# A change to a kernel

A Trainium2 kernel in raw Bass. Each change is traced through the code before it is run; then its result is given, and at the end why.

## The inputs

From the reference program:

~~~python
kernel_name = 'mk_conv_preact_d1_conv_nhwc512_f459be'
_drawn_inputs = setup_inputs
def setup_inputs(seed: int = 0):
    np.random.seed(seed)
    _w = jnp.asarray
    def _rec_inputs():
        import jax
        import jax.numpy as jnp
        _gk = jax.random.key(seed)
        x = -0.000125 + 0.9999 * jax.random.normal(jax.random.fold_in(_gk, 1), (16, 64, 64, 512), jnp.float32)
        return x
    x = _rec_inputs()
    def _L0_conv_setup():
        import jax, jax.numpy as jnp
        import numpy as np
        B, H, W, C = (16, 64, 64, 512)
        C2 = C // 2
        LN_EPS = 0.001
        key = jax.random.key(seed)
        ks = jax.random.split(key, 8)
        s = 0.02
        return {'x': jax.random.normal(ks[0], (B, H, W, C), dtype=jnp.float32), 'ch_wv_w': jax.random.normal(ks[1], (C, C2), dtype=jnp.float32) * s, 'ch_wv_b': jnp.zeros((C2,), jnp.float32), 'ch_wq_w': jax.random.normal(ks[2], (C, 1), dtype=jnp.float32) * s, 'ch_wq_b': jnp.zeros((1,), jnp.float32), 'ch_wz_w': jax.random.normal(ks[3], (C2, C), dtype=jnp.float32) * s, 'ch_wz_b': jnp.zeros((C,), jnp.float32), 'ln_gamma': jnp.ones((C,), jnp.float32), 'ln_beta': jnp.zeros((C,), jnp.float32), 'sp_wv_w': jax.random.normal(ks[4], (C, C2), dtype=jnp.float32) * s, 'sp_wv_b': jnp.zeros((C2,), jnp.float32), 'sp_wq_w': jax.random.normal(ks[5], (C, C2), dtype=jnp.float32) * s, 'sp_wq_b': jnp.zeros((C2,), jnp.float32)}
    _L0_conv_all = _L0_conv_setup()
    _L0_conv_in = {k: v for k, v in _L0_conv_all.items() if k in ('ch_wv_w', 'ch_wv_b', 'ch_wq_w', 'ch_wq_b', 'ch_wz_w', 'ch_wz_b', 'ln_gamma', 'ln_beta', 'sp_wv_w', 'sp_wv_b', 'sp_wq_w', 'sp_wq_b', )}
    del _L0_conv_all
    return {
        "x": x,
        "L0_conv_ch_wv_w": _L0_conv_in["ch_wv_w"],
        "L0_conv_ch_wv_b": _L0_conv_in["ch_wv_b"],
        "L0_conv_ch_wq_w": _L0_conv_in["ch_wq_w"],
        "L0_conv_ch_wq_b": _L0_conv_in["ch_wq_b"],
        "L0_conv_ch_wz_w": _L0_conv_in["ch_wz_w"],
        "L0_conv_ch_wz_b": _L0_conv_in["ch_wz_b"],
        "L0_conv_ln_gamma": _L0_conv_in["ln_gamma"],
        "L0_conv_ln_beta": _L0_conv_in["ln_beta"],
        "L0_conv_sp_wv_w": _L0_conv_in["sp_wv_w"],
        "L0_conv_sp_wv_b": _L0_conv_in["sp_wv_b"],
        "L0_conv_sp_wq_w": _L0_conv_in["sp_wq_w"],
        "L0_conv_sp_wq_b": _L0_conv_in["sp_wq_b"],
    }
def setup_inputs(seed=0):
    import zlib
    import numpy as np
    out = dict(_drawn_inputs(seed))
    spreads = {'L0_conv_ch_wv_b': (0.0, 1.134),
     'L0_conv_ch_wz_b': (0.0, 0.345),
     'L0_conv_ln_gamma': (1.0, 0.6),
     'L0_conv_ln_beta': (0.0, 0.8),
     'L0_conv_sp_wv_b': (0.0, 2.0),
     'L0_conv_sp_wq_b': (0.0, 2.0)}
    factors = {'L0_conv_ch_wv_w': 8.0,
     'L0_conv_ch_wq_w': 8.0,
     'L0_conv_sp_wv_w': 25.089,
     'L0_conv_sp_wq_w': 64.0}
    for name, (base, spread) in spreads.items():
        noise = np.random.default_rng([zlib.crc32(name.encode()), seed]).standard_normal(out[name].shape)
        drawn = base * np.exp(spread * noise) if base else spread * noise
        out[name] = jnp.asarray(drawn.astype(out[name].dtype))
    for name, factor in factors.items():
        out[name] = (out[name] * factor).astype(out[name].dtype)
    return out
~~~

## The kernel

This version passes the check below. Parts that the changes do not touch are left out, as marked.

~~~python
from contextlib import ExitStack
import concourse.bass as bass
from concourse import mybir
F32 = mybir.dt.float32
BF16 = mybir.dt.bfloat16
ALU = mybir.AluOpType
ACT = mybir.ActivationFunctionType
AX = mybir.AxisListType
P = 128
IMAGES, TOKENS, C = 16, 64 * 64, 512
TILES = TOKENS // P
J = C // P
D = C // 2
H = D // P
GROUP = 16
BLOCK = 64
# ... lines 17 to 19 left out
QUADS = TILES // QUAD
CHUNKS = TILES // CHUNK
PART = 16
PARTS = (0, PART, TILES)
SHARED = 6
DVE_DOTS = TILES - SHARED
STRIPS = 4
SW = P // STRIPS
GN_EPS, LN_EPS = 1e-5, 1e-3
EVENTS = (
# ... lines 30 to 38 stand in the diff
class Image:
    def __init__(self, b, slot, use):
        self.b, self.slot, self.use = b, slot, use
    def at(self, count, n):
        return self.b * count + n
def comes(value):
    return not isinstance(value, int) or value > 0
def image(i, off):
    return Image(i * 2 + off, off % 2, i + off // 2)
def build(nc, x, w, out):
    ctx = ExitStack()
    with ctx:
        def sb(name, shape, dt=F32):
            return ctx.enter_context(nc.sbuf_tensor(name, shape, dt))
        def sem(name):
            return ctx.enter_context(nc.semaphore(name))
        xs = sb("xs", [P, 2, TILES, C])
        stage = sb("stage", [P, 2, CHUNK, C])
        shiftb = sb("shiftb", [P, 4, C])
        q_junk = sb("q_junk", [P, 2, C], BF16)
        t_junk = sb("t_junk", [P, 2, C], BF16)
        partial = sb("partial", [P, C])
        diag = sb("diag", [P, J, P])
        u_row = sb("u_row", [P, 2, C])
        w_row = sb("w_row", [P, 2, C])
        wvz = sb("wvz", [P, J, C])
# ... lines 65 to 67 left out
        wv2t = sb("wv2t", [P, H, C])
        ident = sb("ident", [P, P])
        ident_block = sb("ident_block", [P, BLOCK])
        ones = sb("ones", [P, P])
        block16 = sb("block16", [P, P])
        sel = sb("sel", [P, 2])
        wq_col = sb("wq_col", [P, J])
        bv_col = sb("bv_col", [P, H])
# ... lines 76 to 78 left out
        bv2_col = sb("bv2_col", [P, H])
# ... lines 80 to 90 left out
        qdot = sb("qdot", [P, TILES])
        logit = sb("logit", [P, TILES])
# ... lines 93 to 101 left out
        prob = sb("prob", [P, TILES])
# ... lines 103 to 106 left out
        pool_y = sb("pool_y", [P, J])
# ... lines 108 to 118 left out
        zden = sb("zden", [P, J])
        cw = sb("cw", [P, J])
        ucol = sb("ucol", [P, J])
        wcol = sb("wcol", [P, J])
        ycent = sb("ycent", [P, J])
        ymean = sb("ymean", [P, J])
        qrow = sb("qrow", [1, D])
        qmax = sb("qmax", [1, 1])
# ... lines 127 to 136 stand in the diff
        tden = sb("tden", [P, TILES])
        gate = sb("gate", [P, 2, TILES])
        halves = sb("halves", [P, J])
        def bank(name):
            return ctx.enter_context(nc.psum_tensor(name, [P, C], F32))
        gram_ps = bank("gram_ps")
        sum_ps = bank("sum_ps")
        weighted_ps = bank("weighted_ps")
        wq_ps = bank("wq_ps")
        v_ps = bank("v_ps")
        small = bank("small")
        part_ps = (weighted_ps, wq_ps)
        part_sums = (diag[:].rearrange("p j c -> p (j c)"), partial[:])
        w_diag = partial[:].rearrange("p (j c) -> p j c", c=P)
        gain_ps = [bank("gain0"), bank("gain1")]
        ev = {name: sem(name) for name in EVENTS + PART_EVENTS}
# ... lines 153 to 174 left out
        added = sem("added")
# ... lines 176 to 178 left out
        wv_t = stage[:, 0, 0:H, :]
        wz = stage[:, 0, H:2 * H, :]
        block = ctx.enter_context(nc.Block())
        def phases(engine, phase):
# ... lines 183 to 186 left out
            last = IMAGES - 1
            phase(image(last // 2, 0), image(last // 2, 1), None)
        LAST = image((IMAGES - 1) // 2, 1)
        @block.sync
        def _(sp):
            def load(img, q):
                tiles = slice(q * QUAD, (q + 1) * QUAD)
                if not (isinstance(img.b, int) and img.b < 2):
                    sp.wait_ge(scaled, img.at(TILES, QUAD * (q + 1) - 2 * TILES))
                sp.dma_start(xs[:, img.slot, tiles, :],
                             xv[bass.ds(img.b, 1), :, tiles, :].rearrange("o p t c -> (o p) t c")
                             ).then_inc(loaded[img.slot][q], 16)
            def store(img, k):
                sp.wait_ge(added, img.at(TILES, (k + 1) * CHUNK))
                sp.dma_start(ov[bass.ds(img.b, 1), :, k * CHUNK:(k + 1) * CHUNK, :].rearrange("o p t c -> (o p) t c"),
                             stage[:, k % 2, :, :]).then_inc(stored[k % 2], 16)
            def phase(prev, cur, nxt):
                def loads(lo, hi):
                    if nxt:
                        for q in range(lo, hi):
                            load(nxt, q)
                def stores(lo, hi):
# ... lines 209 to 216 stand in the diff
                stores(3, 4)
            for dst, src in ((wq_col, w["ch_wq_w"]), (bv_col, w["ch_wv_b"]), (bz_col, w["ch_wz_b"]),
                             (gamma, w["ln_gamma"]), (beta, w["ln_beta"]), (bv2_col, w["sp_wv_b"]),
                             (bq2_row, w["sp_wq_b"].rearrange("(o d) -> o d", o=1)),
                             (bq, w["ch_wq_b"].rearrange("(o d) -> o d", o=1).to_broadcast([P, 1]))):
                sp.dma_start(dst[:], src).then_inc(vectors_in, 16)
            for q in range(QUADS):
# ... lines 224 to 227 left out
            sp.dma_start(wv2t[:], w["sp_wv_w_t"].rearrange("(h p) c -> p h c", p=P)).then_inc(spatial_in, 16)
            phases(sp, phase)
            for k in range(CHUNKS):
                store(LAST, k)
# ... lines 232 to 234 left out
        def _(pool):
            nc.gpsimd.memset(ident[:], 0.0).then_inc(made, 1)
            nc.gpsimd.memset(ones[:], 1.0).then_inc(made, 1)
            nc.gpsimd.memset(block16[:], 1.0 / GROUP).then_inc(made, 1)
            nc.gpsimd.memset(sel[:, 0:1], 1.0 / (SW * TOKENS)).then_inc(made, 1)
            nc.gpsimd.memset(sel[:, 1:2], 1.0 / SW).then_inc(made, 1)
# ... lines 241 to 243 left out
            nc.gpsimd.affine_select(out=ident[:], in_=ident[:], compare_op=ALU.not_equal, fill=1.0, base=0,
                                    pattern=[[-1, P]], channel_multiplier=1).then_inc(made, 1)
            blocks = block16[:].rearrange("p (g e) -> p g e", e=GROUP)
            nc.gpsimd.affine_select(out=blocks, in_=blocks, compare_op=ALU.is_ge, fill=0.0, base=0,
# ... lines 248 to 250 left out
            nc.gpsimd.affine_select(out=blocks, in_=blocks, compare_op=ALU.is_ge, fill=0.0, base=GROUP - 1,
                                    pattern=[[GROUP, P // GROUP], [0, GROUP]], channel_multiplier=-1
                                    ).then_inc(made, 1)
            def add(img, lo, hi):
                for t in range(lo, hi):
                    pool.wait_ge(scaled, img.at(TILES, t + 1))
                    pool.wait_ge(gain_done, img.at(TILES, t + 1))
                    dst = stage[:, t // CHUNK % 2, t % CHUNK, :]
                    nc.gpsimd.tensor_tensor(dst, dst, shiftb[:, t % 4, :], ALU.add).then_inc(added, 1)
# ... lines 260 to 270 stand in the diff
                nc.gpsimd.tensor_tensor(rs[:, img.slot, :], var[:], halves[:], ALU.pow).then_inc(ev["rs"], 1)
            def layer_power(img):
                pool.wait_ge(ev["z_var"], img.b + 1)
# ... lines 274 to 293 stand in the diff
                for t in range(lo, hi):
                    s = gate[:, img.slot, t:t + 1]
                    if t % CHUNK == 0:
                        act.wait_ge(gate_done, img.at(CHUNKS, t // CHUNK + 1))
                    if comes(img.at(TILES, t - 3)):
                        act.wait_ge(added, img.at(TILES, t - 3))
                    nc.scalar.activation(shiftb[:, t % 4, :], w_row[:, img.slot, :], ACT.Copy, scale=s)
                    if comes(img.at(TILES, t - 1)):
                        act.wait_ge(scaled, img.at(TILES, t - 1))
                    nc.scalar.activation(gain_ps[t % 2][:], u_row[:, img.slot, :], ACT.Identity, scale=s,
                                         bias=1.0).then_inc(gain_done, 1)
# ... lines 305 to 311 stand in the diff
                act.wait_ge(ev["max_neg"], cur.at(2, h + 1))
                c = slice(PARTS[h], PARTS[h + 1])
                nc.scalar.activation(prob[:, c], logit[:, c], ACT.Exp, bias=neg_max[:, h:h + 1],
                                     accum_out=mass[:, h:h + 1]).then_inc(ev["probs"], 1)
            def sums_out(cur, h):
                act.wait_ge(ev["weighted_ps"], cur.at(2, h + 1))
                nc.scalar.activation(part_sums[h], part_ps[h][:], ACT.Copy).then_inc(ev["weighted"], 1)
            def gate_exps(img, k):
                act.wait_ge(t_dotted, img.at(TILES, (k + 1) * CHUNK))
                c = slice(k * CHUNK, (k + 1) * CHUNK)
                nc.scalar.activation(texp[:, c], tdot[:, c], ACT.Exp, scale=-1.0, bias=shift[:]
                                     ).then_inc(gate_exp, 1)
            def stats(img):
# ... lines 325 to 337 stand in the diff
                sums_out(cur, 0)
                probs(cur, 1)
                act.wait_ge(ev["max_lower"], cur.b + 1)
                nc.scalar.activation(factor[:], neg_max[:], ACT.Exp, scale=-1.0, bias=neg_all[:]
# ... lines 342 to 382 stand in the diff
        def _(pe):
            pe.wait_ge(made, CONSTS + 1)
            def gram(img, lo, hi):
                for t in range(lo, hi):
                    if t % QUAD == 0:
                        pe.wait_ge(loaded[img.slot][t // QUAD], img.use * 16 + 16)
                    if t == 0:
# ... lines 390 to 393 left out
                    tile = xs[:, img.slot, t, :]
                    s = (t % STRIPS) * SW
                    nc.tensor.matmul(sum_ps[s:s + SW, :], ones[:, 0:SW], tile, start=t < STRIPS,
                                     stop=t >= TILES - STRIPS)
                    for j in range(J):
                        for e in range(SIDES):
                            cols = tile[:, j * P + e * BLOCK:j * P + (e + 1) * BLOCK]
                            last = nc.tensor.matmul(gram_ps[e * BLOCK:(e + 1) * BLOCK, j * BLOCK:(j + 1) * BLOCK],
                                                    cols, cols, start=t == 0 and j == 0,
                                                    stop=t == TILES - 1 and j == J - 1, skip_group_check=True)
                    if t == TILES - 1:
                        last.then_inc(ev["stat_ps"], 1)
            def row(dst, column_diag):
                return nc.tensor.matmul(dst[:], ones[:], column_diag.rearrange("p j c -> p (j c)"),
                                        start=True, stop=True)
            def pool_part(cur, h):
                pe.wait_ge(ev["weighted"], cur.at(2, h + 1))
                for j in range(J):
                    last = nc.tensor.matmul(part_ps[h][:, j:j + 1], part_sums[h][:, j * P:(j + 1) * P],
                                            sel[:, 1:2], start=True, stop=True)
                last.then_inc(ev["pooled_ps"], 1)
            def stats(img):
                pe.wait_ge(ev["sum_copied"], img.b + 1)
                for j in range(J):
                    last = nc.tensor.matmul(small[:, j:j + 1], partial[:, j * P:(j + 1) * P], sel[:, 0:1],
                                            start=True, stop=True)
                last.then_inc(ev["stat_group_ps"], 1)
                pe.wait_ge(ev["stat_mean"], img.b + 1)
                pe.wait_ge(ev["square_col"], img.b + 1)
                nc.tensor.matmul(small[:, 8:8 + 2 * J], block16[:], stat[:, img.slot, :], start=True,
                                        stop=True).then_inc(ev["stat_group"], 1)
                pe.wait_ge(ev["mwq_col"], img.b + 1)
                nc.tensor.matmul(small[:, 16:17], ones[:], mwq_sum[:], start=True, stop=True)
                pe.wait_ge(ev["wq_diag"], img.b + 1)
                row(wq_ps, diag[:]).then_inc(ev["wq_row"], 1)
            def softmax(cur, h, fill):
# ... lines 430 to 441 stand in the diff
                if h == 1:
                    nc.tensor.matmul(small[:, 62:64], ones[:], mass[:], start=True, stop=True
                                     ).then_inc(ev["mass_ps"], 1)
                lo, hi = PARTS[h], PARTS[h + 1]
                for t in range(lo, hi):
                    s = (t % STRIPS) * SW
                    last = nc.tensor.matmul(part_ps[h][s:s + SW, :], prob[:, t:t + 1].to_broadcast([P, SW]),
                                            xs[:, cur.slot, t, :], start=t < lo + STRIPS, stop=t >= hi - STRIPS)
                last.then_inc(ev["weighted_ps"], 1)
            def columns(dst, weight, rhs, blocks, depth):
                for o in range(blocks):
                    for i in range(depth):
                        last = nc.tensor.matmul(dst[:, o:o + 1], weight[:, i, o * P:(o + 1) * P], rhs[:, i:i + 1],
# ... lines 455 to 469 stand in the diff
                    last = nc.tensor.matmul(small[0:1, D:2 * D], ymean[:, j:j + 1], wq2[:, j, :], start=j == 0,
                                            stop=j == J - 1)
                last.then_inc(ev["q_ps"], 1)
                pe.wait_ge(ev["u_diag"], cur.b + 1)
                row(weighted_ps, diag[:]).then_inc(ev["u_ps"], 1)
                pe.wait_ge(ev["w_diag"], cur.b + 1)
                row(wq_ps, w_diag).then_inc(ev["w_ps"], 1)
                pe.wait_ge(ev["q_inv"], cur.b + 1)
                for h in range(H):
                    last = nc.tensor.matmul(small[:, 40 + h:41 + h], qrow[:, h * P:(h + 1) * P], ainv[:],
# ... lines 480 to 503 stand in the diff
            stats(image(0, 0))
            pe.wait_ge(weights_in, 16 * 2)
            pe.wait_ge(vectors_in, 16 * 8)
            for j in range(J):
                if j >= 2:
                    pe.wait_ge(product, j - 1)
                for h in range(H):
                    last = nc.tensor.matmul(gain_ps[j % 2][:], wv_t[:, h, j * P:(j + 1) * P], wz[:, h, :],
                                            start=h == 0, stop=h == H - 1)
                last.then_inc(product_ps, 1)
            columns(small[:, 52:52 + J], wz, bv_col, J, H).then_inc(bias_ps, 1)
            pe.wait_ge(bias, 2)
            nc.tensor.matmul(small[:, 56:57], ones[:], bvz_sum[:], start=True, stop=True).then_inc(bias_ps, 1)
# ... lines 517 to 519 left out
        def _(dve):
# ... lines 521 to 523 left out
            v.tensor_scalar(bq_part[:], bq[:], 1.0 / P, None, ALU.mult).then_inc(bq_parted, 1)
# ... lines 525 to 528 left out
            def dots(img, lo, hi, row_ps, dst, junk, dotted, count):
                for t in range(lo, hi):
                    if comes(img.at(count, t - 1)):
                        dve.wait_ge(dotted, img.at(count, t - 1))
                    v.tensor_tensor_reduce(out=junk[:, t % 2, :], in0=xs[:, img.slot, t, :], in1=row_ps[:],
                                           scale=1.0, scalar=0.0, op0=ALU.mult, op1=ALU.add,
                                           accum_out=dst[:, t:t + 1]).then_inc(dotted, 1)
            def q_dots(img, lo, hi):
                dots(img, lo, hi, wq_ps, qdot, q_junk, q_dotted, DVE_DOTS)
            def gate_dots(img, lo, hi):
                dots(img, lo, hi, v_ps, tdot, t_junk, t_dotted, TILES)
            def gates(img, k):
                c = slice(k * CHUNK, (k + 1) * CHUNK)
                dve.wait_ge(gate_exp, img.at(CHUNKS, k + 1))
                v.tensor_scalar(tden[:, c], texp[:, c], 1.0, None, ALU.add).then_inc(gate_den, 1)
                dve.wait_ge(gate_den, img.at(CHUNKS, k + 1))
                v.reciprocal(gate[:, img.slot, c], tden[:, c]).then_inc(gate_done, 1)
            def scale(img, lo, hi):
                for t in range(lo, hi):
                    k, r = t // CHUNK, t % CHUNK
                    if r == 0:
                        if comes(img.at(16 * CHUNKS // 2, 16 * (k // 2))):
                            dve.wait_ge(stored[k % 2], img.at(16 * CHUNKS // 2, 16 * (k // 2)))
                    dve.wait_ge(gain_done, img.at(TILES, t + 1))
                    v.tensor_tensor(stage[:, k % 2, r, :], xs[:, img.slot, t, :], gain_ps[t % 2][:],
                                    ALU.mult).then_inc(scaled, 1)
            def part_max(img, h):
                c = slice(PARTS[h], PARTS[h + 1])
                dve.wait_ge(q_dotted, img.at(DVE_DOTS, min(PARTS[h + 1], DVE_DOTS)))
                if h == 1:
                    dve.wait_ge(q_summed, img.at(SHARED, SHARED))
                v.tensor_scalar(logit[:, c], qdot[:, c], small[:, 16:17], None, ALU.add, ALU.max,
                                accum_out=lmax[:, h:h + 1]).then_inc(ev["logits_max"], 1)
                dve.wait_ge(ev["logits_max"], img.at(2, h + 1))
            def whole_max(img, h):
                dve.wait_ge(ev["max_t"], img.at(2, h + 1))
                v.tensor_reduce(one_max[:], small[0:1, P:2 * P], AX.X, ALU.max).then_inc(ev["max_one"], 1)
            def lower_max(img, h):
                dve.wait_ge(ev["max_ps"], img.at(2, h + 1))
                v.tensor_copy(neg_max[:, h:h + 1], small[:, 60:61]).then_inc(ev["max_neg"], 1)
            def diagonal(dst, column, name):
                ins = v.tensor_tensor(dst, ident[:].unsqueeze(1).to_broadcast([P, J, P]),
                                      column.unsqueeze(2).to_broadcast([P, J, P]), ALU.mult)
                ins.then_inc(ev[name], 1)
            def stats(img, cur):
                def fill(dot, tile):
                    if cur:
                        gate_dots(cur, dot[0], dot[1])
                        scale(cur, tile[0], tile[1])
                dve.wait_ge(ev["stat_ps"], img.b + 1)
                for j in range(J):
                    last = v.tensor_tensor_reduce(out=diag[:, j, 0:BLOCK],
                                                  in0=gram_ps[:, j * BLOCK:(j + 1) * BLOCK], in1=ident_block[:],
                                                  scale=1.0 / TOKENS, scalar=0.0, op0=ALU.mult, op1=ALU.add,
# ... lines 583 to 592 stand in the diff
                dve.wait_ge(ev["stat_group_sb"], img.b + 1)
                v.tensor_tensor(m2[:], g[:, 0:J], g[:, 0:J], ALU.mult).then_inc(ev["stat_m2"], 1)
                dve.wait_ge(ev["stat_m2"], img.b + 1)
# ... lines 596 to 602 stand in the diff
                diagonal(diag[:], wqs[:], "wq_diag")
# ... lines 604 to 610 stand in the diff
                        scale(prev, lo, hi)
                def dots_prev(lo, hi):
                    if prev:
# ... lines 614 to 627 stand in the diff
                whole_max(cur, 0)
                q_dots(cur, PART + 2, PART + 4)
# ... lines 630 to 663 stand in the diff
                                       in1=pool_a[:], op0=ALU.mult, op1=ALU.add).then_inc(ev["pooled_n"], 1)
# ... lines 665 to 692 stand in the diff
                v.reciprocal(cw[:], zden[:]).then_inc(ev["cw"], 1)
                dve.wait_ge(ev["cw"], cur.b + 1)
                v.tensor_tensor(ucol[:], cw[:], r, ALU.mult).then_inc(ev["u"], 1)
                dve.wait_ge(ev["u"], cur.b + 1)
                v.tensor_tensor(ymean[:], ycent[:], ucol[:], ALU.mult).then_inc(ev["y_mean"], 1)
# ... lines 698 to 749 stand in the diff
                v.tensor_reduce(wvz_sum[:, j:j + 1], gain_ps[j % 2][:], AX.X, ALU.add).then_inc(product_sum, 1)
                dve.wait_ge(product_sum, j + 1)
                v.tensor_scalar(wvz_mean[:, j:j + 1], wvz_sum[:, j:j + 1], 1.0 / C, None, ALU.mult
                                ).then_inc(product_mean, 1)
                dve.wait_ge(product_mean, j + 1)
                v.tensor_scalar(wvz[:, j, :], gain_ps[j % 2][:], wvz_mean[:, j:j + 1], None, ALU.subtract
                                ).then_inc(product, 1)
            dve.wait_ge(bias_ps, 1)
            v.tensor_tensor(bvz[:], small[:, 52:52 + J], bz_col[:], ALU.add).then_inc(bias, 1)
            dve.wait_ge(bias, 1)
            v.tensor_reduce(bvz_sum[:], bvz[:], AX.X, ALU.add).then_inc(bias, 1)
            dve.wait_ge(bias_ps, 2)
            v.tensor_scalar(bvz_mean[:], small[:, 56:57], 1.0 / C, None, ALU.mult).then_inc(bias, 1)
            dve.wait_ge(bias, 3)
# ... lines 764 to 774 stand in the diff
    import numpy as np
    import concourse.bacc as bacc
    from concourse.bass_utils import run_bass_kernel_spmd as run
    nc = bacc.Bacc("TRN2", target_bir_lowering=False, num_devices=1)
    arrays = {"x": np.ascontiguousarray(inputs["x"])}
    for name in ("ch_wv_b", "ch_wq_w", "ch_wq_b", "ch_wz_w", "ch_wz_b", "ln_gamma", "ln_beta",
                 "sp_wv_b", "sp_wq_w", "sp_wq_b"):
# ... lines 782 to 791 left out
~~~

## The check

Each version is built for the chip and then run in the instruction-level simulator with its race detector on. The run must end, and the outputs must be finite and agree with the reference within bounds. A version can fail by a data race, a semaphore race, a deadlock, NaN or inf, wrong values, a read of memory that it has not written, or a refusal by the build. The simulator fills memory that was never written with NaN and refuses most reads of bytes that still belong to an earlier tile. The race detector takes semaphore waits and drains, with what follows from them, as order. Queue order serves between TensorE's matmuls and transposes, except in the row-tile case below; on another engine it does not order a compute instruction's write after an earlier compute instruction's read, whatever the distance. It also counts as data races, when nothing orders them, two engines on one PSUM bank and 32-partition quadrant, reads included; two matmuls from different row tiles of one tiling mode into one bank and quadrant; and two Pool instructions in which different Q7 cores both read or both write the same 16 partitions, the cores being counted from each operand's start partition. A wait on an engine's compute instruction covers its earlier compute instructions. Most reads of SBUF or PSUM bytes last written under another tensor's name are refused, padding included.

## Change 1, to the kernel above

~~~diff
--- before.py
+++ after.py
@@ -30,9 +30,9 @@
     "sum_copied", "square_col", "stat_ps", "stat_mean", "stat_group_ps", "stat_group", "stat_group_sb", "stat_m2",
     "stat_var", "rs", "wq_col", "mwq_col", "wq_diag", "wq_row", "wq_copied",
     "max_lower", "factor", "mass_ps", "mass_sum", "mass_inv", "part_weight", "pooled_a", "pooled_n", "pooled",
-    "z_ps", "z", "z_sq", "z_var_ps", "z_var", "z_rstd", "z_gamma", "z_beta", "z_exp", "z_den", "cw", "u", "w",
-    "y_cent", "y_mean", "q_ps", "q_row", "q_max", "q_exp", "q_inv", "a_ps", "a", "k_ps", "v_col",
-    "shift_a", "shift_b", "shift_ps", "shift", "v_diag", "v_row", "u_diag", "u_ps", "u_row", "w_diag", "w_ps",
+    "z_row_ps", "z_row", "z_ps", "z", "z_sq", "z_var_ps", "z_var", "z_rstd", "z_gamma", "z_beta", "z_exp", "z_den", "cw", "u", "w",
+    "y_cent", "y_mean", "q_ps", "q_row", "q_max", "q_exp", "q_inv", "a_ps", "a", "k_ps", "a_bias",
+    "shift", "v_row", "u_diag", "u_ps", "u_row", "w_diag", "w_ps",
     "w_row",
 )
 PART_EVENTS = ("logits_max", "max_t", "max_one", "max_ps", "max_neg", "probs", "weighted_ps", "weighted", "pooled_ps")
@@ -127,10 +127,7 @@
         asum = sb("asum", [1, 1])
         ainv = sb("ainv", [1, 1])
         acol = sb("acol", [P, H])
-        kcol = sb("kcol", [P, J])
-        terms = sb("terms", [P, J])
-        vm = sb("vm", [P, 1])
-        vm_ab = sb("vm_ab", [P, 1])
+        a_bias = sb("a_bias", [P, 1])
         shift = sb("shift", [P, 1])
         tdot = sb("tdot", [P, TILES])
         texp = sb("texp", [P, TILES])
@@ -209,8 +206,10 @@
                     if prev:
                         for k in range(lo, hi):
                             store(prev, k)
-                loads(0, 4)
-                stores(0, 2)
+                loads(0, 3)
+                stores(0, 1)
+                loads(3, 4)
+                stores(1, 2)
                 loads(4, 6)
                 stores(2, 3)
                 loads(6, 8)
@@ -260,11 +259,11 @@
             def products(img, prev):
                 pool.wait_ge(ev["wq_copied"], img.b + 1)
                 if prev:
-                    pool.wait_ge(added, prev.at(TILES, 16))
+                    pool.wait_ge(added, prev.at(TILES, 14))
                 for n in range(SHARED):
                     if comes(img.at(SHARED, n - 1)):
                         pool.wait_ge(q_summed, img.at(SHARED, n - 1))
-                    nc.gpsimd.tensor_tensor(shiftb[:, 2 + n % 2, :], xs[:, img.slot, DVE_DOTS + n, :], partial[:],
+                    nc.gpsimd.tensor_tensor(shiftb[:, n % 2, :], xs[:, img.slot, DVE_DOTS + n, :], partial[:],
                                             ALU.mult).then_inc(q_product, 1)
             def group_power(img):
                 pool.wait_ge(ev["stat_var"], img.b + 1)
@@ -274,20 +273,20 @@
                 nc.gpsimd.tensor_tensor(zrstd[:], zvar[:], halves[:, 0:1], ALU.pow).then_inc(ev["z_rstd"], 1)
             def phase(prev, cur, nxt):
                 if prev:
-                    add(prev, 8, 16)
+                    add(prev, 7, 14)
                 products(cur, prev)
                 if prev:
-                    add(prev, 16, 23)
+                    add(prev, 14, 18)
                 layer_power(cur)
                 if prev:
-                    add(prev, 23, 32)
-                add(cur, 0, 5)
+                    add(prev, 18, 32)
+                add(cur, 0, 2)
                 if nxt:
                     group_power(nxt)
-                add(cur, 5, 8)
+                add(cur, 2, 7)
             group_power(image(0, 0))
             phases(pool, phase)
-            add(LAST, 8, 32)
+            add(LAST, 7, 32)
         @block.scalar
         def _(act):
             def gains(img, lo, hi):
@@ -305,7 +304,7 @@
             def product_sums(img, lo, hi):
                 for n in range(lo, hi):
                     act.wait_ge(q_product, img.at(SHARED, n + 1))
-                    part = shiftb[:, 2 + n % 2, :]
+                    part = shiftb[:, n % 2, :]
                     nc.scalar.activation(part, part, ACT.Copy, accum_out=qdot[:, DVE_DOTS + n:DVE_DOTS + n + 1]
                                          ).then_inc(q_summed, 1)
             def probs(cur, h):
@@ -325,13 +324,10 @@
                 act.wait_ge(ev["stat_ps"], img.b + 1)
                 nc.scalar.activation(partial[:], sum_ps[:], ACT.Copy).then_inc(ev["sum_copied"], 1)
             def phase(prev, cur, nxt):
-                if prev:
-                    gate_exps(prev, 2)
-                    gains(prev, 8, 9)
                 act.wait_ge(ev["wq_row"], cur.b + 1)
                 nc.scalar.activation(partial[:], wq_ps[:], ACT.Copy).then_inc(ev["wq_copied"], 1)
                 if prev:
-                    gains(prev, 9, 18)
+                    gains(prev, 8, 16)
                 product_sums(cur, 0, 3)
                 probs(cur, 0)
                 product_sums(cur, 3, SHARED)
@@ -342,41 +338,41 @@
                                      ).then_inc(ev["factor"], 1)
                 if prev:
                     act.wait_ge(q_summed, cur.at(SHARED, SHARED))
-                    gains(prev, 18, 20)
+                    gate_exps(prev, 2)
                 sums_out(cur, 1)
                 if prev:
-                    gains(prev, 20, 24)
-                    gate_exps(prev, 3)
-                    gains(prev, 24, 26)
+                    gains(prev, 16, 18)
+                act.wait_ge(ev["z_row_ps"], cur.b + 1)
+                nc.scalar.activation(partial[:], weighted_ps[:], ACT.Copy).then_inc(ev["z_row"], 1)
+                if prev:
+                    gains(prev, 18, 21)
                 act.wait_ge(ev["z_beta"], cur.b + 1)
                 nc.scalar.activation(zexp[:], zbet[:], ACT.Exp, scale=-1.0).then_inc(ev["z_exp"], 1)
                 if prev:
-                    gains(prev, 26, 28)
+                    gains(prev, 21, 24)
                 act.wait_ge(ev["q_max"], cur.b + 1)
                 nc.scalar.activation(qrow[:], qrow[:], ACT.Exp, bias=qmax[:], accum_out=asum[:]
                                      ).then_inc(ev["q_exp"], 1)
-                if prev:
-                    gains(prev, 28, 29)
                 act.wait_ge(ev["u_ps"], cur.b + 1)
                 nc.scalar.activation(u_row[:, cur.slot, :], weighted_ps[:], ACT.Copy).then_inc(ev["u_row"], 1)
-                if prev:
-                    gains(prev, 29, 30)
                 act.wait_ge(ev["w_ps"], cur.b + 1)
                 nc.scalar.activation(w_row[:, cur.slot, :], wq_ps[:], ACT.Copy).then_inc(ev["w_row"], 1)
                 if prev:
-                    gains(prev, 30, 32)
+                    gate_exps(prev, 3)
+                    gains(prev, 24, 32)
                 act.wait_ge(ev["shift"], cur.b + 1)
                 gate_exps(cur, 0)
-                gains(cur, 0, 2)
-                gate_exps(cur, 1)
-                gains(cur, 2, 5)
+                gains(cur, 0, 3)
                 if nxt:
                     stats(nxt)
-                gains(cur, 5, 8)
+                gains(cur, 3, 6)
+                gate_exps(cur, 1)
+                gains(cur, 6, 8)
             stats(image(0, 0))
             phases(act, phase)
+            gains(LAST, 8, 12)
             gate_exps(LAST, 2)
-            gains(LAST, 8, 15)
+            gains(LAST, 12, 15)
             gate_exps(LAST, 3)
             gains(LAST, 15, 32)
         @block.tensor
@@ -430,12 +426,12 @@
                 pe.wait_ge(ev["logits_max"], cur.at(2, h + 1))
                 nc.tensor.transpose(small[0:1, P:2 * P], lmax[:, h:h + 1], ident[:]).then_inc(ev["max_t"], 1)
                 if h == 0:
-                    fill(11, 12)
+                    fill(8, 9)
                 pe.wait_ge(ev["max_one"], cur.at(2, h + 1))
                 nc.tensor.matmul(small[:, 60:61], neg_row[:], one_max[:], start=True, stop=True
                                  ).then_inc(ev["max_ps"], 1)
                 if h == 0:
-                    fill(12, 13)
+                    fill(9, 10)
                 else:
                     pool_part(cur, 0)
                 pe.wait_ge(ev["probs"], cur.at(2, h + 1))
@@ -455,15 +451,24 @@
                                                 start=i == 0, stop=i == depth - 1)
                 return last
             def channel(cur, fill):
-                fill(14, 15)
+                fill(10, 11)
                 pool_part(cur, 1)
-                fill(15, 16)
                 pe.wait_ge(ev["pooled"], cur.b + 1)
-                columns(small[:, 28:28 + J], wvz, pool_y, J, J).then_inc(ev["z_ps"], 1)
+                for i in range(J):
+                    last = nc.tensor.matmul(weighted_ps[i * SW:(i + 1) * SW, :],
+                                            pool_y[:, i:i + 1].to_broadcast([P, SW]), wvz[:, i, :],
+                                            start=True, stop=True)
+                last.then_inc(ev["z_row_ps"], 1)
+                fill(11, 12)
+                pe.wait_ge(ev["z_row"], cur.b + 1)
+                for j in range(J):
+                    last = nc.tensor.matmul(small[:, 28 + j:29 + j], partial[:, j * P:(j + 1) * P], sel[:, 1:2],
+                                            start=True, stop=True)
+                last.then_inc(ev["z_ps"], 1)
                 pe.wait_ge(ev["z_sq"], cur.b + 1)
                 nc.tensor.matmul(small[:, 36:37], ones[:], zsq[:], start=True, stop=True
                                  ).then_inc(ev["z_var_ps"], 1)
-                fill(16, 17)
+                fill(12, 14)
             def spatial(cur, fill):
                 pe.wait_ge(ev["y_mean"], cur.b + 1)
                 for j in range(J):
@@ -480,24 +485,23 @@
                                             start=True, stop=True)
                 last.then_inc(ev["a_ps"], 1)
                 pe.wait_ge(ev["a"], cur.b + 1)
-                columns(small[:, 44:44 + J], wv2t, acol, J, H).then_inc(ev["k_ps"], 1)
-                fill(17, 18)
-                pe.wait_ge(ev["v_diag"], cur.b + 1)
-                row(v_ps, diag[:]).then_inc(ev["v_row"], 1)
-                pe.wait_ge(ev["shift_b"], cur.b + 1)
-                nc.tensor.matmul(small[:, 48:49], ones[:], vm_ab[:], start=True, stop=True
-                                 ).then_inc(ev["shift_ps"], 1)
+                for h in range(H):
+                    nc.tensor.matmul(v_ps[:], acol[:, h:h + 1].to_broadcast([P, P]), wv2t[:, h, :], start=h == 0,
+                                     stop=h == H - 1)
+                for h in range(H):
+                    last = nc.tensor.matmul(small[:, 48:49], acol[:, h:h + 1].to_broadcast([P, P]),
+                                            bv2_col[:, h:h + 1], start=h == 0, stop=h == H - 1)
+                last.then_inc(ev["k_ps"], 1)
             def phase(prev, cur, nxt):
                 def fill(lo, hi):
                     if nxt:
                         gram(nxt, lo, hi)
-                fill(0, 11)
+                fill(0, 8)
                 softmax(cur, 0, fill)
-                fill(13, 14)
                 softmax(cur, 1, fill)
                 channel(cur, fill)
                 spatial(cur, fill)
-                fill(18, TILES)
+                fill(14, TILES)
                 if nxt:
                     stats(nxt)
             gram(image(0, 0), 0, TILES)
@@ -583,10 +587,10 @@
                                                   accum_out=stat[:, img.slot, J + j:J + j + 1])
                 last.then_inc(ev["square_col"], 1)
                 dve.wait_ge(ev["square_col"], img.b + 1)
-                fill((19, 20), (4, 5))
+                fill((13, 14), (2, 2))
                 dve.wait_ge(ev["stat_group_ps"], img.b + 1)
                 v.tensor_copy(stat[:, img.slot, 0:J], small[:, 0:J]).then_inc(ev["stat_mean"], 1)
-                fill((20, 21), (5, 5))
+                fill((14, 14), (2, 3))
                 dve.wait_ge(ev["stat_group"], img.b + 1)
                 g = gstat[:, img.slot, :]
                 v.tensor_copy(g, small[:, 8:8 + 2 * J]).then_inc(ev["stat_group_sb"], 1)
@@ -596,7 +600,7 @@
                 v.scalar_tensor_tensor(out=var[:], in0=g[:, J:2 * J], scalar=GN_EPS, in1=m2[:], op0=ALU.add,
                                             op1=ALU.subtract).then_inc(ev["stat_var"], 1)
                 dve.wait_ge(ev["stat_var"], img.b + 1)
-                fill((21, 22), (5, 6))
+                fill((14, 15), (3, 4))
                 dve.wait_ge(ev["rs"], img.b + 1)
                 v.tensor_tensor(wqs[:], wq_col[:], rs[:, img.slot, :], ALU.mult).then_inc(ev["wq_col"], 1)
                 dve.wait_ge(ev["wq_col"], img.b + 1)
@@ -604,7 +608,7 @@
                 v.tensor_tensor_reduce(out=mwq[:], in0=g[:, 0:J], in1=wqs[:], scale=-1.0, scalar=bq_part[:],
                                        op0=ALU.mult, op1=ALU.add, accum_out=mwq_sum[:]
                                        ).then_inc(ev["mwq_col"], 1)
-                fill((22, 24), (6, 8))
+                fill((15, 16), (4, 7))
             def phase(prev, cur, nxt):
                 def fill_prev(lo, hi):
                     if prev:
@@ -614,14 +618,13 @@
                         gate_dots(prev, lo, hi)
                 m = gstat[:, cur.slot, 0:J]
                 r = rs[:, cur.slot, :]
-                fill_prev(8, 9)
                 dve.wait_ge(ev["wq_copied"], cur.b + 1)
                 q_dots(cur, 0, 1)
                 if prev:
-                    gates(prev, 2)
-                for n in range(1, 8):
-                    q_dots(cur, n, n + 1)
-                    fill_prev(8 + n, 9 + n)
+                    gates(prev, 1)
+                for n in range(7):
+                    fill_prev(7 + n, 8 + n)
+                    q_dots(cur, 1 + n, 2 + n)
                 q_dots(cur, 8, PART)
                 part_max(cur, 0)
                 q_dots(cur, PART, PART + 2)
@@ -630,34 +633,37 @@
                 lower_max(cur, 0)
                 q_dots(cur, PART + 4, DVE_DOTS)
                 part_max(cur, 1)
-                dots_prev(24, 25)
+                dots_prev(16, 17)
                 whole_max(cur, 1)
-                dots_prev(25, 26)
+                dots_prev(17, 18)
                 lower_max(cur, 1)
-                fill_prev(16, 17)
+                dots_prev(18, 19)
                 dve.wait_ge(ev["max_neg"], cur.at(2, 2))
                 v.tensor_tensor(neg_all[:], neg_max[:, 0:1], neg_max[:, 1:2], ALU.min
                                 ).then_inc(ev["max_lower"], 1)
-                dots_prev(26, 27)
-                fill_prev(17, 18)
+                fill_prev(14, 15)
+                dots_prev(19, 20)
                 dve.wait_ge(ev["factor"], cur.b + 1)
                 dve.wait_ge(ev["mass_ps"], cur.b + 1)
                 v.tensor_tensor_reduce(out=mass_junk[:], in0=small[:, 62:64], in1=factor[:], scale=1.0, scalar=0.0,
                                        op0=ALU.mult, op1=ALU.add, accum_out=mass_sum[:]
                                        ).then_inc(ev["mass_sum"], 1)
-                dots_prev(27, 28)
+                dots_prev(20, 21)
                 dve.wait_ge(ev["mass_sum"], cur.b + 1)
                 v.reciprocal(inv_mass[:], mass_sum[:]).then_inc(ev["mass_inv"], 1)
-                fill_prev(18, 19)
+                dots_prev(21, 22)
                 dve.wait_ge(ev["mass_inv"], cur.b + 1)
                 v.tensor_scalar(part_weight[:], factor[:], inv_mass[:], None, ALU.mult
                                 ).then_inc(ev["part_weight"], 1)
-                dots_prev(28, 29)
+                dots_prev(22, 24)
                 dve.wait_ge(ev["part_weight"], cur.b + 1)
                 dve.wait_ge(ev["pooled_ps"], cur.at(2, 1))
                 v.scalar_tensor_tensor(out=pool_a[:], in0=part_ps[0][:, 0:J], scalar=part_weight[:, 0:1], in1=m,
                                        op0=ALU.mult, op1=ALU.subtract).then_inc(ev["pooled_a"], 1)
-                fill_prev(19, 20)
+                fill_prev(15, 16)
+                dots_prev(24, 25)
+                if prev:
+                    gates(prev, 2)
                 dve.wait_ge(ev["pooled_ps"], cur.at(2, 2))
                 dve.wait_ge(ev["pooled_a"], cur.b + 1)
                 v.scalar_tensor_tensor(out=pool_n[:], in0=part_ps[1][:, 0:J], scalar=part_weight[:, 1:2],
@@ -665,28 +671,25 @@
                 dve.wait_ge(ev["pooled_n"], cur.b + 1)
                 v.tensor_tensor(pool_y[:], pool_n[:], r, ALU.mult).then_inc(ev["pooled"], 1)
                 v.tensor_tensor(ycent[:], stat[:, cur.slot, 0:J], m, ALU.subtract).then_inc(ev["y_cent"], 1)
-                dots_prev(29, 30)
-                fill_prev(20, 21)
-                dots_prev(30, 31)
-                fill_prev(21, 22)
-                dots_prev(31, 32)
-                fill_prev(22, 23)
+                dots_prev(25, 26)
+                fill_prev(16, 17)
+                dots_prev(26, 27)
+                fill_prev(17, 18)
                 dve.wait_ge(ev["z_ps"], cur.b + 1)
                 v.tensor_tensor(zcent[:], small[:, 28:28 + J], bvz[:], ALU.add).then_inc(ev["z"], 1)
                 dve.wait_ge(ev["z"], cur.b + 1)
                 v.tensor_tensor_reduce(out=zjunk[:], in0=zcent[:], in1=zcent[:], scale=1.0 / C, scalar=0.0,
                                        op0=ALU.mult, op1=ALU.add, accum_out=zsq[:]).then_inc(ev["z_sq"], 1)
                 v.tensor_tensor(zgam[:], zcent[:], gamma[:], ALU.mult).then_inc(ev["z_gamma"], 1)
-                if prev:
-                    gates(prev, 3)
+                dots_prev(27, 28)
                 dve.wait_ge(ev["z_var_ps"], cur.b + 1)
                 v.tensor_scalar(zvar[:], small[:, 36:37], LN_EPS, None, ALU.add).then_inc(ev["z_var"], 1)
-                fill_prev(23, 24)
+                fill_prev(18, 19)
                 dve.wait_ge(ev["z_gamma"], cur.b + 1)
                 dve.wait_ge(ev["z_rstd"], cur.b + 1)
                 v.scalar_tensor_tensor(out=zbet[:], in0=zgam[:], scalar=zrstd[:], in1=beta[:], op0=ALU.mult,
                                        op1=ALU.add).then_inc(ev["z_beta"], 1)
-                fill_prev(24, 25)
+                dots_prev(28, 29)
                 dve.wait_ge(ev["z_exp"], cur.b + 1)
                 v.tensor_scalar(zden[:], zexp[:], 1.0, None, ALU.add).then_inc(ev["z_den"], 1)
                 dve.wait_ge(ev["z_den"], cur.b + 1)
@@ -698,52 +701,50 @@
                 diagonal(diag[:], ucol[:], "u_diag")
                 v.scalar_tensor_tensor(out=wcol[:], in0=ucol[:], scalar=-1.0, in1=m, op0=ALU.mult,
                                        op1=ALU.mult).then_inc(ev["w"], 1)
-                fill_prev(25, 26)
+                fill_prev(19, 20)
                 dve.wait_ge(ev["w"], cur.b + 1)
                 diagonal(w_diag, wcol[:], "w_diag")
+                dots_prev(29, 30)
+                fill_prev(20, 21)
                 dve.wait_ge(ev["q_ps"], cur.b + 1)
                 v.tensor_tensor(qrow[:], small[0:1, D:2 * D], bq2_row[:], ALU.add).then_inc(ev["q_row"], 1)
                 dve.wait_ge(ev["q_row"], cur.b + 1)
                 v.tensor_reduce(qmax[:], qrow[:], AX.X, ALU.max, negate=True).then_inc(ev["q_max"], 1)
-                fill_prev(26, 27)
+                dots_prev(30, 32)
                 dve.wait_ge(ev["q_exp"], cur.b + 1)
                 v.reciprocal(ainv[:], asum[:]).then_inc(ev["q_inv"], 1)
-                fill_prev(27, 28)
+                fill_prev(21, 22)
                 dve.wait_ge(ev["a_ps"], cur.b + 1)
                 v.tensor_copy(acol[:], small[:, 40:40 + H]).then_inc(ev["a"], 1)
                 dve.wait_ge(ev["a"], cur.b + 1)
-                fill_prev(28, 30)
+                fill_prev(22, 24)
+                if prev:
+                    gates(prev, 3)
                 dve.wait_ge(ev["k_ps"], cur.b + 1)
-                v.tensor_tensor(kcol[:], small[:, 44:44 + J], ucol[:], ALU.mult).then_inc(ev["v_col"], 1)
-                dve.wait_ge(ev["v_col"], cur.b + 1)
-                dve.wait_ge(ev["u_ps"], cur.b + 1)
-                diagonal(diag[:], kcol[:], "v_diag")
-                v.tensor_tensor_reduce(out=terms[:], in0=kcol[:], in1=m, scale=1.0, scalar=0.0, op0=ALU.mult,
-                                       op1=ALU.add, accum_out=vm[:]).then_inc(ev["shift_a"], 1)
-                dve.wait_ge(ev["shift_a"], cur.b + 1)
-                v.tensor_tensor_reduce(out=terms[:, 0:H], in0=acol[:], in1=bv2_col[:], scale=-1.0, scalar=vm[:],
-                                       op0=ALU.mult, op1=ALU.add, accum_out=vm_ab[:]
-                                       ).then_inc(ev["shift_b"], 1)
-                fill_prev(30, 32)
+                v.tensor_scalar(a_bias[:], small[:, 48:49], -1.0, None, ALU.mult).then_inc(ev["a_bias"], 1)
+                fill_prev(24, 25)
+                dve.wait_ge(ev["a_bias"], cur.b + 1)
+                dve.wait_ge(ev["w_row"], cur.b + 1)
+                v.tensor_tensor_reduce(out=q_junk[:, 0, :], in0=v_ps[:], in1=w_row[:, cur.slot, :], scale=-1.0,
+                                       scalar=a_bias[:], op0=ALU.mult, op1=ALU.add, accum_out=shift[:]
+                                       ).then_inc(ev["shift"], 1)
+                dve.wait_ge(ev["u_row"], cur.b + 1)
+                v.tensor_tensor(v_ps[:], v_ps[:], u_row[:, cur.slot, :], ALU.mult).then_inc(ev["v_row"], 1)
+                fill_prev(25, 26)
                 dve.wait_ge(ev["v_row"], cur.b + 1)
-                gate_dots(cur, 0, 4)
-                dve.wait_ge(ev["shift_ps"], cur.b + 1)
-                v.tensor_copy(shift[:], small[:, 48:49]).then_inc(ev["shift"], 1)
-                gate_dots(cur, 4, 12)
+                for n in range(6):
+                    gate_dots(cur, n, 1 + n)
+                    fill_prev(26 + n, 27 + n)
+                gate_dots(cur, 6, 12)
                 gates(cur, 0)
-                gate_dots(cur, 12, 16)
                 scale(cur, 0, 1)
-                gate_dots(cur, 16, 17)
+                gate_dots(cur, 12, 13)
                 scale(cur, 1, 2)
-                gates(cur, 1)
-                for n in range(2):
-                    gate_dots(cur, 17 + n, 18 + n)
-                    scale(cur, 2 + n, 3 + n)
                 if nxt:
                     stats(nxt, cur)
                 else:
-                    gate_dots(cur, 19, 24)
-                    scale(cur, 4, 8)
+                    gate_dots(cur, 13, 16)
+                    scale(cur, 2, 7)
             stats(image(0, 0), None)
             for j in range(J):
                 dve.wait_ge(product_ps, j + 1)
@@ -764,11 +765,14 @@
             v.tensor_scalar(bvz[:], bvz[:], bvz_mean[:], None, ALU.subtract).then_inc(bias, 1)
             dve.wait_ge(bias, 4)
             phases(dve, phase)
-            gate_dots(LAST, 24, 28)
+            gates(LAST, 1)
+            gate_dots(LAST, 16, 20)
+            scale(LAST, 7, 9)
+            gate_dots(LAST, 20, 24)
+            scale(LAST, 9, 12)
             gates(LAST, 2)
-            scale(LAST, 8, 10)
-            gate_dots(LAST, 28, 32)
-            scale(LAST, 10, 14)
+            gate_dots(LAST, 24, 32)
+            scale(LAST, 12, 14)
             gates(LAST, 3)
             scale(LAST, 14, 32)
 def kernel(**inputs):
~~~

### Trace

1. The diff, hunk by hunk.
- Events: z_row_ps, z_row and a_bias are added; v_col, shift_a, shift_b, shift_ps and v_diag go.
- Buffers: kcol, terms, vm and vm_ab go; a_bias [P,1] is added.
- SP: loads and stores are interleaved differently.
- Pool: products move from shiftb slots 2,3 to 0,1, and the add ranges change.
- ACT: product_sums uses slots 0,1; gains and gate_exps are regrouped; a copy weighted_ps -> partial is added.
- PE: gram fills are regrouped; z is formed as strips in weighted_ps, then folded into small[:, 28:32]; v_ps and small[:, 48:49] come straight from acol.
- DVE: dots and scales are regrouped; shift is a reduce over v_ps and w_row; v_ps is multiplied in place by u_row.
- Tail for LAST is regrouped.

2. Shiftb slots. Does a product overwrite a live shift row? Pool waits `added, prev.at(TILES, 14)`, so tiles 0 to 13 are consumed, including t=12 (slot 0) and t=13 (slot 1). ACT runs `gains(prev, 8, 16)` first, where t=14 and t=15 use slots 2 and 3. The next use of slot 0 is t=16, after ACT's wait for all of q_summed. No live row is hit.

3. The z strips. Four matmuls write `weighted_ps[i * SW:(i + 1) * SW, :]`, one quadrant each, with K=128, so there is a single row tile. DVE's read of weighted_ps columns 0:4 (pool_a) precedes `pooled`, which PE waits on. ACT waits z_row_ps and copies into partial. PE's earlier read of partial, pool_part(cur, 1), precedes pooled too. Each strip has 32 equal rows and `sel[:, 1:2]` is 1/32, so the fold sums the four i blocks correctly. DVE's w_diag write to partial comes after its z_ps wait, hence after PE's read. This closes.

4. v_ps by PE. Old readers are the gate_dots of prev; `dots_prev(30, 32)` is issued before `a`, and PE waits `ev["a"]`. Operands: acol broadcast as the stationary operand is a form prob already has; bv2_col is now read by PE, whose `pe.wait_ge(vectors_in, 16 * 8)` covers all eight vectors. The spatial weight wait for PE is not printed; no verdict is drawn from it. Bank small: PE's next write, stats(nxt), follows sum_copied, which ACT issues after its wait on shift, which follows a_bias. This is ordered.

5. Arithmetic of shift. w = -u·m, so -Σ v·w = Σ k·u·m, and the seed a_bias is -a·bv2. This equals the old sum. The values agree.

6. DVE's pair on v_ps. The first instruction reads `in0=v_ps[:]`, writes q_junk slot 0 and shift, and increments shift. Then comes `dve.wait_ge(ev["u_row"], cur.b + 1)`, then `v.tensor_tensor(v_ps[:], v_ps[:], u_row...)`, a write of the whole bank. Does any wait order that write after the earlier read? u_row is incremented by ACT's copy, which ACT issues before its w_row copy. DVE already waited for w_row before the reduce, so u_row is satisfied earlier and says nothing about the reduce. No wait on `ev["shift"]` stands on DVE between the two; only ACT waits on it. The Trainium skill's Vector engine page says the pipeline DRAIN is a start gap, not a data-visibility fence; the check itself says queue order on this engine does not order a write after an earlier read. So the read of v_ps by the reduce and the in-place write are unordered, on every image, image 0 included.

7. The other parts of that pair. q_junk slot 0 was last written by q_dots t=24, whose completion part_max waits for. The next image's q_dots follow gates(cur, 0), which waits gate_exp, which follows shift on ACT. The later gate_dots wait v_row. Only the v_ps pair is open.

8. The gain/scale ring. gains for t waits `scaled` at t-1, that is tiles up to t-2.
- First group 8 to 15: t=15 needs tile 13; DVE's loop runs `fill_prev(7 + n, 8 + n)` for n=0..6, tiles 7 to 13. Fine.
- t=17 needs tile 15, scaled before `pooled_ps` second part. sums_out(cur, 1) is ahead of it. Fine.
- t=20 needs tile 18, scaled by `fill_prev(18, 19)` before z_beta; fine.
- Group `gains(prev, 21, 24)`: t=23 needs count 22, that is tile 21. ACT issues q_exp only after it. DVE scales tile 20 in `fill_prev(20, 21)`, then waits `ev["q_exp"]`, and only afterwards does `fill_prev(21, 22)`.
Is another source of `scaled` possible? Only scale increments it, and cur's tiles come after prev's. So ACT waits for tile 21 and DVE waits for q_exp: a cycle, in the first phase that has a prev.

9. Gate order around that. gate_exps(prev, 2) needs 24 dots, and `dots_prev(22, 24)` is reachable since factor is issued earlier. gates(prev, 1) needs gate_exp 2, issued in the previous phase. Neither adds another cycle.

10. Weighing. Two faults stand. The cycle at t=23 needs a prev, so it can only come in the second image's phase or later. The unordered read and write of v_ps occurs in image 0's phase, where prev is None and no cycle binds, and it holds on every schedule. With the detector on, the race on v_ps is met first; the hang is the alternative if races were reported only after the run. The forecast is a data race.

Verdict before the run: it fails with a data race (chance of passing: 2 in 100).

### Result

The version deadlocked.

~~~text
DeadlockException: Deadlock detected!
simulate(): machine quiescent with 48 timeline(s) still parked — deadlock:
  core 0 I-1202: parked on SemWait { wait: SyncWait { sync_type: semaphore, id: 204, ant_name: Some("scaled"), wait_mode: sem_ge_reg, wait_value: None, wait_reg: Some("Activation_tmp_1199") }, receive_overhead_ns: 8 }
  core 0 I-2849: parked on SemWait { wait: SyncWait { sync_type: semaphore, id: 145, ant_name: Some("q_inv"), wait_mode: sem_ge_reg, wait_value: None, wait_reg: Some("PE_tmp_2633") }, receive_overhead_ns: 29 }
[cut]
~~~

## Trying a fix

Step 8 found it: I-1202 is ACT parked on `scaled`, at t=23 of `gains(prev, 21, 24)`; I-2849 is PE parked on `q_inv`. The message is cut. `fill_prev(21, 22)` must precede DVE's `q_exp` wait. Step 6's pair on `v_ps` needs a wait on `shift`.

~~~diff
--- before.py
+++ after.py
@@ -712,7 +712,7 @@
                 v.tensor_reduce(qmax[:], qrow[:], AX.X, ALU.max, negate=True).then_inc(ev["q_max"], 1)
                 dots_prev(30, 32)
+                fill_prev(21, 22)
                 dve.wait_ge(ev["q_exp"], cur.b + 1)
                 v.reciprocal(ainv[:], asum[:]).then_inc(ev["q_inv"], 1)
-                fill_prev(21, 22)
                 dve.wait_ge(ev["a_ps"], cur.b + 1)
                 v.tensor_copy(acol[:], small[:, 40:40 + H]).then_inc(ev["a"], 1)
@@ -729,4 +729,5 @@
                                        scalar=a_bias[:], op0=ALU.mult, op1=ALU.add, accum_out=shift[:]
                                        ).then_inc(ev["shift"], 1)
+                dve.wait_ge(ev["shift"], cur.b + 1)
                 dve.wait_ge(ev["u_row"], cur.b + 1)
                 v.tensor_tensor(v_ps[:], v_ps[:], u_row[:, cur.slot, :], ALU.mult).then_inc(ev["v_row"], 1)
~~~

Tile 21's scale needs only the gain of t=21, which ACT can issue with tile 19 scaled and tile 17 added. Count 22 then arrives before `q_exp`, and t=23 proceeds. DVE's wait on `shift` follows its own increment, so it cannot block. Retracing the later gains, adds, stores and the tail for `LAST` closes without another cycle. The remaining risk is a race that the deadlock hid, or a left-out wait for `wv2t`. Chance of passing: 85 in 100.

The patched version passed the check.

The run confirms that the cycle is gone; the patched version was not run on a chip. Moving `fill_prev(21, 22)` cures it but gives up that scale as fill between `q_inv` and the `a_ps` wait. "Must precede" is too strong: t=23 could instead follow `q_exp`. The wait on `shift` plays no part in curing the cycle. It orders the write of `v_ps` after the reduce's read, as the check's stated rule asks, but no run tested the kernel with the moved line and without that wait. Whether TensorE waits for `wv2t` before it reads it rests on left-out lines; the kernel before the change already read `wv2t` in `spatial`, and both it and the patched version passed.

## Why change 1 failed

The rule is the code's: each engine executes its waits in queue order, and only `scale` increments `scaled`. Before the change, `gains(prev, 26, 28)` stood ahead of `q_exp`; t = 27 needed tile 25, which `fill_prev(25, 26)` scaled before VectorE's `q_exp` wait. A chip would hang too, as the semaphores are real; the Trainium skill's page on debugging hangs lists unsatisfiable semaphore waits as a cause. Not run on a chip.

The trace in hindsight. Step 8 found the cycle with the right numbers. Step 10 went wrong by ranking step 6 above it: "With the detector on, the race on v_ps is met first". Image 0's phase holds the `v_ps` pair and lies before the hang, yet the run ended as a deadlock and its printed message names no race.

Step 6 took the stated rule that queue order does not order a write after an earlier read, and saw no wait on `shift` between the reduce and the in-place multiply. No run reported a race there. The patched version guards the pair, so its pass does not show that the wait was needed. The runs neither confirm nor refute step 6; by the stated rule its pair is unordered. The skill-page support was thin: the Vector engine page's measurements are of stale reads after a write, while this pair is a write after a read.

Before the run, the cycle was a certainty resting on two printed queues. The claim that a race would be reported before the hang was never checked against anything printed.

To carry over. When work is regrouped between engines that share a ring of slots, recount at each cross-engine wait what every engine has issued by then: here `gains` at t needs t - 1 scaled tiles before ScalarE can raise `q_exp`.
